# A change to a kernel

A Trainium2 kernel in raw Bass. Each change is traced through the code before it is run; then its result is given, and at the end why.

## The inputs

From the reference program:

~~~python
kernel_name = 'mk_dlrm_tower_d1_rec_r8_325c94'
~~~

The reference program's inputs, by name, type and shape:

~~~text
dense_ctx: float32 [2048, 16]
ids: int32 [2048, 40]
tbl_0: float32 [12500, 64]
tbl_1: float32 [1250, 64]
tbl_2: float32 [1250, 64]
tbl_3: float32 [125000, 64]
tbl_4: float32 [1250, 64]
tbl_5: float32 [12500, 64]
tbl_6: float32 [125000, 64]
tbl_7: float32 [1000, 64]
tbl_8: float32 [1000, 64]
tbl_9: float32 [125000, 64]
tbl_10: float32 [12500, 64]
tbl_11: float32 [1250, 64]
tbl_12: float32 [12500, 64]
tbl_13: float32 [1250, 64]
tbl_14: float32 [1000, 64]
tbl_15: float32 [1250, 64]
tbl_16: float32 [1250, 64]
tbl_17: float32 [1250, 64]
tbl_18: float32 [1250, 64]
tbl_19: float32 [1250, 64]
tbl_20: float32 [1000, 64]
tbl_21: float32 [1000, 64]
tbl_22: float32 [1250, 64]
tbl_23: float32 [1000, 64]
tbl_24: float32 [1250, 64]
tbl_25: float32 [12500, 64]
tbl_26: float32 [12500, 64]
tbl_27: float32 [1250, 64]
tbl_28: float32 [1250, 64]
tbl_29: float32 [12500, 64]
tbl_30: float32 [1250, 64]
tbl_31: float32 [1000, 64]
tbl_32: float32 [1000, 64]
tbl_33: float32 [1000, 64]
tbl_34: float32 [1000, 64]
tbl_35: float32 [1250, 64]
tbl_36: float32 [1250, 64]
tbl_37: float32 [1000, 64]
tbl_38: float32 [1000, 64]
tbl_39: float32 [1250, 64]
W_top1: float32 [796, 512]
b_top1: float32 [512]
W_top2: float32 [512, 256]
b_top2: float32 [256]
W_top3: float32 [256, 1]
L0_rec_W: float32 [780, 64, 64]
~~~

## The kernel

This version passes the check below.

~~~python
import concourse.bass as bass
import concourse.mybir as mybir
import numpy as np
from contextlib import ExitStack
B, F, D, DENSE = 2048, 40, 64, 16
N1, N2 = 512, 256
P128 = 128
GROUPS = 4
GB = B // GROUPS
TILES = GB // P128
PAIRS = F // 2
def unit_list():
    out = []
    for k in reversed(range(PAIRS)):
        out += [(k, jp) for jp in range(PAIRS - 1, k, -1)]
        if k % 2 == 0:
            out.append((k, k))
    return out
UNITS = unit_list()
NU = len(UNITS)
QUADS = NU // 2
ZT = 7
FIRST_QUADS = QUADS - 32 * (ZT // 2)
DENSE_ROW = 16
W_COLS = 2 * D
W_UNITS, W_SLOTS = 10, 3
W_LOADS = NU // W_UNITS
START = {}
for _n, (_k, _jp) in enumerate(UNITS):
    START.setdefault(_k, _n)
START[PAIRS - 1] = 0
def z_part(q):
    return (0, q) if q < FIRST_QUADS else (1 + (q - FIRST_QUADS) // 32, (q - FIRST_QUADS) % 32)
def part_end(p):
    return FIRST_QUADS + 32 * p
def z_place(block, half):
    part, at = z_part(block // 4)
    if part == 0:
        return 32 * (block % 4) + 2 * at + half, 0
    return 32 * (block % 4) + at, 2 * part - 1 + half
def unit_pairs(n):
    k, jp = UNITS[n]
    if k == jp:
        return [(0, 1, 2 * k, 2 * k + 1, False), (1, 0, 2 * k + 2, 2 * k + 3, True)]
    return [(b, h, 2 * k + b, 2 * jp + h, False) for b in range(2) for h in range(2)]
def z_slot(g, t):
    return ZT if t == 0 and g % 2 else t
U_SLOTS, P_SLOTS, STAGE_SLOTS = 3, 12, 6
BATCH = 2
PACE = 6.4
RAMP_UNITS, UNITS_PER_PAIR, PAIR_LEAD = 112, 10, 18
MLP_STEPS = N1 // P128 + N2 // P128 + 1
TOTAL = GROUPS * NU
def tr_at(m):
    g, r = divmod(m, PAIRS)
    if g == 0:
        first = START[PAIRS - 1 - r]
        return first - 0.5 + 0.01 * r if r < 9 else min(first - 4.5, PACE * m - 16)
    return RAMP_UNITS + UNITS_PER_PAIR * (m - PAIRS) + PAIR_LEAD + 0.3
def gather_after(m, i):
    if m < PAIRS:
        return 0
    return RAMP_UNITS + UNITS_PER_PAIR * (m - PAIRS) + i * UNITS_PER_PAIR // (2 * TILES)
def red_at(q):
    batch = 2 * q // BATCH
    return min((batch + 3) * BATCH - 0.5 + 0.0001 * (q % BATCH), TOTAL - 0.4 + 0.0001 * q)
def mlp_at(g, m):
    at = red_at((g + 1) * QUADS - 1)
    if g == GROUPS - 1:
        return at + 0.01 * (m + 1)
    return at + (m + 1) * BATCH + 0.1 + (BATCH if m >= 4 else 0) + (BATCH if m == 6 else 0)
def pe_order():
    steps = [(tr_at(m), ("tr", *divmod(m, PAIRS))) for m in range(GROUPS * PAIRS)]
    steps += [(n, ("main", *divmod(n, NU))) for n in range(TOTAL)]
    steps += [(red_at(q), ("red", *divmod(q, QUADS))) for q in range(GROUPS * QUADS)]
    steps += [(mlp_at(g, m), ("mlp", g, m)) for g in range(GROUPS) for m in range(MLP_STEPS)]
    return [s for _, s in sorted(steps, key=lambda x: x[0])]
PE_STEPS = pe_order()
U_USES = [s for s in PE_STEPS if s[0] != "red"]
U_AT = {s: k for k, s in enumerate(U_USES)}
ZP = 1 + ZT // 2
def act_order():
    steps = [(tr_at(m) + 0.001, ("v", *divmod(m, PAIRS))) for m in range(GROUPS * PAIRS)]
    steps += [(red_at(g * QUADS + part_end(p) - 1) + 0.001, ("z", g, p)) for g in range(GROUPS) for p in range(ZP)]
    steps += [(mlp_at(g, m) + 0.001, ("mlp", g, m)) for g in range(GROUPS) for m in range(MLP_STEPS)]
    return [s for _, s in sorted(steps, key=lambda x: x[0])]
def build(nc, ids, tables, dense_t, w_units, w1, b1, w2, b2, w3, y):
    fp32, i32 = mybir.dt.float32, mybir.dt.int32
    ALU = mybir.AluOpType
    ACT = mybir.ActivationFunctionType
    ctx = ExitStack()
    with ctx:
        def sb(name, shape, dt=fp32):
            return ctx.enter_context(nc.sbuf_tensor(name, shape, dt))
        def sem(name):
            return ctx.enter_context(nc.semaphore(name))
        V = sb("V", [P128, 2, PAIRS, GB])
        wf = sb("wf", [P128, W_SLOTS, W_UNITS * W_COLS])
        P = sb("P", [P128, P_SLOTS, 2, GB])
        z = sb("z", [P128, ZT + 1, GB])
        w1s = sb("w1s", [P128, ZT, N1])
        w2s = sb("w2s", [P128, N1 // P128, N2])
        w3s = sb("w3s", [P128, N2 // P128])
        b1s = sb("b1s", [P128, N1 // P128])
        b2s = sb("b2s", [P128, N2 // P128])
        h1 = sb("h1", [P128, N1 // P128, GB])
        h2 = sb("h2", [P128, N2 // P128, GB])
        ys = sb("ys", [P128, GB])
        stage = sb("stage", [P128, STAGE_SLOTS, TILES, P128])
        idx = sb("idx", [P128, GROUPS * TILES, F], i32)
        ident = sb("ident", [P128, P128])
        sel = sb("sel", [P128, 62])
        half = sb("half", [P128, 63])
        Ups = ctx.enter_context(nc.psum_tensor("Ups", [P128, U_SLOTS, 2, GB], fp32))
        Zps = ctx.enter_context(nc.psum_tensor("Zps", [P128, 2, GB], fp32))
        idx_loaded = sem("idx_loaded")
        consts_loaded = sem("consts_loaded")
        ident_zeroed = sem("ident_zeroed")
        ident_ready = sem("ident_ready")
        sel_zeroed = sem("sel_zeroed")
        sel_ready = sem("sel_ready")
        gathered = [sem(f"gathered{n}") for n in range(STAGE_SLOTS)]
        wf_loaded = [sem(f"wf_loaded{n}") for n in range(W_SLOTS)]
        dense_loaded = sem("dense_loaded")
        tr_done = sem("tr_done")
        main_done = sem("main_done")
        red_done = sem("red_done")
        mlp_done = sem("mlp_done")
        mul_done = sem("mul_done")
        v_done = sem("v_done")
        z_done = sem("z_done")
        mlp_out = sem("mlp_out")
        y_written = sem("y_written")
        block = ctx.enter_context(nc.Block())
        def wait(eng, s, value):
            if value > 0:
                eng.wait_ge(s, value)
        @block.sync
        def _(sp):
            sp.dma_start(idx[:, :, :], ids).then_inc(idx_loaded, 16)
            for c in range(GROUPS * W_LOADS):
                if c == W_SLOTS:
                    for dst, src in (
                        (w1s[:, :, :], w1),
                        (w2s[:, :, :], w2.rearrange("(k p) n -> p k n", p=P128)),
                        (w3s[:, :], w3),
                        (b1s[:, :], b1),
                        (b2s[:, :], b2),
                    ):
                        sp.dma_start(dst, src).then_inc(consts_loaded, 16)
                wait(sp, main_done, (c - W_SLOTS + 1) * W_UNITS)
                x = c % W_LOADS
                sp.dma_start(wf[:, c % W_SLOTS, :], w_units[:, x * W_UNITS * W_COLS:(x + 1) * W_UNITS * W_COLS]
                             ).then_inc(wf_loaded[c % W_SLOTS], 16)
            sp.wait_ge(y_written, 16 * GROUPS)
        @block.gpsimd
        def _(pool):
            pool.memset(ident[:, :], 0.0).then_inc(ident_zeroed, 1)
            pool.wait_ge(ident_zeroed, 1)
            pool.affine_select(out=ident[:, :], in_=ident[:, :], compare_op=ALU.not_equal, fill=1.0, base=0,
                               pattern=[[-1, P128]], channel_multiplier=1).then_inc(ident_ready, 1)
            pool.wait_ge(idx_loaded, 16)
            for m in range(GROUPS * PAIRS):
                g, r = divmod(m, PAIRS)
                wait(pool, tr_done, m - STAGE_SLOTS + 1)
                for t in range(TILES):
                    for f in range(2):
                        wait(pool, mul_done, gather_after(m, 2 * t + f))
                        field = 2 * (PAIRS - 1 - r) + f
                        pool.indirect_dma_start(
                            out=stage[:, m % STAGE_SLOTS, t, D * f:D * f + D], out_offset=None, in_=tables[field][:, :],
                            in_offset=bass.IndirectOffsetOnAxis(ap=idx[:, g * TILES + t, field:field + 1], axis=0),
                        ).then_inc(gathered[m % STAGE_SLOTS], 16)
        @block.scalar
        def _(act):
            for kind, g, x in act_order():
                if kind == "v":
                    m = g * PAIRS + x
                    slot = U_AT[("tr", g, x)] % U_SLOTS
                    act.wait_ge(tr_done, m + 1)
                    wait(act, mul_done, (g - 1) * NU)
                    act.copy(V[:, g % 2, PAIRS - 1 - x, :], Ups[:, slot, 0, :]).then_inc(v_done, 1)
                elif kind == "z":
                    act.wait_ge(red_done, g * QUADS + part_end(x))
                    if g and x:
                        act.wait_ge(mlp_done, (g - 1) * MLP_STEPS + 4)
                    if g > 1 and not x:
                        act.wait_ge(mlp_done, (g - 2) * MLP_STEPS + 4)
                    if x:
                        act.copy(z[:, 2 * x - 1:2 * x + 1, :], Zps[:, :, :]).then_inc(z_done, 1)
                    else:
                        act.copy(z[:, z_slot(g, 0), :], Zps[:, 0, :]).then_inc(z_done, 1)
                        act.wait_ge(z_done, g * ZP + 1)
                        act.dma_start(z[DENSE_ROW:DENSE_ROW + DENSE, z_slot(g, 0), :],
                                      dense_t[:, g * GB:(g + 1) * GB]).then_inc(dense_loaded, 16)
                else:
                    slot = U_AT[("mlp", g, x)] % U_SLOTS
                    if g == 0 and x == 0:
                        act.wait_ge(consts_loaded, 16 * 5)
                    act.wait_ge(mlp_done, g * MLP_STEPS + x + 1)
                    if x < 4:
                        act.activation(h1[:, x, :], Ups[:, slot, 0, :], ACT.Relu, bias=b1s[:, x:x + 1]
                                       ).then_inc(mlp_out, 1)
                    elif x < 6:
                        act.activation(h2[:, x - 4, :], Ups[:, slot, 0, :], ACT.Relu, bias=b2s[:, x - 4:x - 3]
                                       ).then_inc(mlp_out, 1)
                    else:
                        wait(act, y_written, 16 * g)
                        act.copy(ys[0:1, :], Ups[0:1, slot, 0, :]).then_inc(mlp_out, 1)
                        act.wait_ge(mlp_out, (g + 1) * MLP_STEPS)
                        act.dma_start(y[g * GB:(g + 1) * GB, :].rearrange("n o -> o n"), ys[0:1, :]
                                      ).then_inc(y_written, 16)
        @block.vector
        def _(dve):
            dve.memset(sel[:, :], 0.0).then_inc(sel_zeroed, 1)
            dve.wait_ge(sel_zeroed, 1)
            dve.memset(sel[0:D, 30:31], 1.0).then_inc(sel_ready, 1)
            dve.memset(sel[D:P128, 31:32], 1.0).then_inc(sel_ready, 1)
            dve.memset(half[:, :], 0.0).then_inc(sel_zeroed, 1)
            dve.wait_ge(sel_zeroed, 2)
            dve.memset(half[:, 31:32], 1.0).then_inc(sel_ready, 1)
            for n in range(TOTAL):
                g, x = divmod(n, NU)
                k, jp = UNITS[x]
                slot = U_AT[("main", g, x)] % U_SLOTS
                if k == jp:
                    v = V[:, g % 2, k:k + 2, :]
                else:
                    v = V[:, g % 2, jp:jp + 1, :].to_broadcast([P128, 2, GB])
                dve.wait_ge(main_done, n + 1)
                wait(dve, red_done, (n - P_SLOTS) // 2 + 1)
                dve.tensor_tensor(P[:, n % P_SLOTS, :, :], Ups[:, slot, :, :], v, ALU.mult).then_inc(mul_done, 1)
        @block.tensor
        def _(pe):
            pe.wait_ge(ident_ready, 1)
            pe.wait_ge(sel_ready, 3)
            def wait_slot(step):
                k = U_AT[step] - U_SLOTS
                if k < 0:
                    return
                kind, g, x = U_USES[k]
                if kind == "main":
                    pe.wait_ge(mul_done, g * NU + x + 1)
                elif kind == "tr":
                    pe.wait_ge(v_done, g * PAIRS + x + 1)
                else:
                    pe.wait_ge(mlp_out, g * MLP_STEPS + x + 1)
            for step in PE_STEPS:
                kind, g, x = step
                if kind != "red":
                    wait_slot(step)
                    slot = U_AT[step] % U_SLOTS
                if kind == "tr":
                    m = g * PAIRS + x
                    pe.wait_ge(gathered[m % STAGE_SLOTS], 16 * 2 * TILES * (m // STAGE_SLOTS + 1))
                    for t in range(TILES):
                        last = pe.transpose(Ups[:, slot, 0, P128 * t:P128 * (t + 1)], stage[:, m % STAGE_SLOTS, t, :],
                                            ident[:, :])
                    last.then_inc(tr_done, 1)
                elif kind == "main":
                    n = g * NU + x
                    k, jp = UNITS[x]
                    c, u = divmod(n, W_UNITS)
                    if u == 0:
                        pe.wait_ge(wf_loaded[c % W_SLOTS], 16 * (c // W_SLOTS + 1))
                    pe.wait_ge(v_done, g * PAIRS + PAIRS - k)
                    for strip in range(4):
                        for b in range(2):
                            rows, out = slice(D * b, D * b + D), slice(32 * strip, 32 * strip + 32)
                            pair = k + 1 if b and k == jp else k
                            at = u * W_COLS + 32 * strip
                            last = pe.matmul(Ups[out, slot, b, :], wf[rows, c % W_SLOTS, at:at + 32],
                                             V[rows, g % 2, pair, :], start=True, stop=True)
                    last.then_inc(main_done, 1)
                elif kind == "red":
                    part, at = z_part(x)
                    pe.wait_ge(mul_done, g * NU + 2 * x + 2)
                    if at == 0:
                        wait(pe, z_done, g * ZP + part)
                    for strip in range(4):
                        n = g * NU + 2 * x + strip // 2
                        out = slice(32 * strip, 32 * strip + 32)
                        start, stop = at == 0, x + 1 == part_end(part)
                        if part == 0:
                            last = pe.matmul(Zps[out, 0, :], sel[:, 30 - 2 * at:62 - 2 * at],
                                             P[:, n % P_SLOTS, strip % 2, :], start=start, stop=stop)
                            continue
                        for h in range(2):
                            rows = slice(D * h, D * h + D)
                            last = pe.matmul(Zps[out, h, :], half[rows, 31 - at:63 - at],
                                             P[rows, n % P_SLOTS, strip % 2, :], start=start, stop=stop)
                    last.then_inc(red_done, 1)
                elif x < 4:
                    if x == 0:
                        pe.wait_ge(consts_loaded, 16 * 5)
                        pe.wait_ge(dense_loaded, 16 * (g + 1))
                    for k in range(ZT):
                        if x == 0 and k in (0, ZT - 2):
                            pe.wait_ge(z_done, g * ZP + (ZP if k else ZP - 1))
                        last = pe.matmul(Ups[:, slot, 0, :], w1s[:, k, P128 * x:P128 * (x + 1)], z[:, z_slot(g, k), :],
                                         start=k == 0, stop=k == ZT - 1)
                    last.then_inc(mlp_done, 1)
                elif x < 6:
                    for k in range(4):
                        if x == 4:
                            pe.wait_ge(mlp_out, g * MLP_STEPS + k + 1)
                        last = pe.matmul(Ups[:, slot, 0, :], w2s[:, k, P128 * (x - 4):P128 * (x - 3)], h1[:, k, :],
                                         start=k == 0, stop=k == 3)
                    last.then_inc(mlp_done, 1)
                else:
                    for k in range(2):
                        pe.wait_ge(mlp_out, g * MLP_STEPS + 5 + k)
                        last = pe.matmul(Ups[0:1, slot, 0, :], w3s[:, k:k + 1], h2[:, k, :], start=k == 0, stop=k == 1)
                    last.then_inc(mlp_done, 1)
def kernel(**inputs):
    import concourse.bacc as bacc
    from concourse.bass_utils import run_bass_kernel_spmd
    W = np.asarray(inputs["L0_rec_W"])
    W1 = np.asarray(inputs["W_top1"])
    first = {}
    for i in range(F):
        first[i] = sum(F - 1 - a for a in range(i))
    wu = np.zeros((2, D, NU, 2, D), W.dtype)
    w1 = np.zeros((P128, ZT, N1), W1.dtype)
    for n in range(NU):
        for block, half, i, j, turned in unit_pairs(n):
            pair = first[i] + j - i - 1
            wu[block, :, n, half, :] = W[pair].T if turned else W[pair]
            row, tile = z_place(2 * n + block, half)
            w1[row, tile] = W1[pair]
    pairs = F * (F - 1) // 2
    w1[DENSE_ROW:DENSE_ROW + DENSE, 0] = W1[pairs:]
    arrays = {
        "ids": np.ascontiguousarray(np.asarray(inputs["ids"]).reshape(B // P128, P128, F).transpose(1, 0, 2)),
        "dense_t": np.ascontiguousarray(np.asarray(inputs["dense_ctx"]).T),
        "w_units": wu.reshape(P128, NU * W_COLS),
        "w1": w1,
        "b1": np.ascontiguousarray(np.asarray(inputs["b_top1"]).reshape(-1, P128).T),
        "w2": np.ascontiguousarray(inputs["W_top2"]),
        "b2": np.ascontiguousarray(np.asarray(inputs["b_top2"]).reshape(-1, P128).T),
        "w3": np.ascontiguousarray(np.asarray(inputs["W_top3"]).reshape(-1, P128).T),
    }
    for f in range(F):
        arrays[f"tbl_{f}"] = np.ascontiguousarray(inputs[f"tbl_{f}"])
    nc = bacc.Bacc("TRN2", target_bir_lowering=False, num_devices=1)
    t = {k: nc.dram_tensor(k, a.shape, mybir.dt.from_np(a.dtype), kind="ExternalInput").ap()
         for k, a in arrays.items()}
    y = nc.dram_tensor("y", [B, 1], mybir.dt.float32, kind="ExternalOutput").ap()
    build(nc, t["ids"], [t[f"tbl_{f}"] for f in range(F)], t["dense_t"], t["w_units"], t["w1"], t["b1"],
          t["w2"], t["b2"], t["w3"], y)
    r = run_bass_kernel_spmd(nc, [arrays], core_ids=[0])
    return r.results[0]["y"]
~~~

## The check

Each version is built for the chip and then run in the instruction-level simulator with its race detector on. The run must end, and the outputs must be finite and agree with the reference within bounds. A version can fail by a data race, a semaphore race, a deadlock, NaN or inf, wrong values, a read of memory that it has not written, or a refusal by the build. The simulator fills memory that was never written with NaN and refuses most reads of bytes that still belong to an earlier tile. The race detector takes semaphore waits and drains, with what follows from them, as order. Queue order serves between TensorE's matmuls and transposes, except in the row-tile case below; on another engine it does not order a compute instruction's write after an earlier compute instruction's read, whatever the distance. It also counts as data races, when nothing orders them, two engines on one PSUM bank and 32-partition quadrant, reads included; two matmuls from different row tiles of one tiling mode into one bank and quadrant; and two Pool instructions in which different Q7 cores both read or both write the same 16 partitions, the cores being counted from each operand's start partition. A wait on an engine's compute instruction covers its earlier compute instructions. Most reads of SBUF or PSUM bytes last written under another tensor's name are refused, padding included.

## Change 1, to the kernel above

~~~diff
--- before.py
+++ after.py
@@ -47,20 +47,20 @@
     return ZT if t == 0 and g % 2 else t
 U_SLOTS, P_SLOTS, STAGE_SLOTS = 3, 12, 6
 BATCH = 2
-PACE = 6.4
-RAMP_UNITS, UNITS_PER_PAIR, PAIR_LEAD = 112, 10, 18
+RAMP_UNITS, UNITS_PER_PAIR, PAIR_LEAD = 138, 10.4, 18
+RUN_PAIRS = 4
 MLP_STEPS = N1 // P128 + N2 // P128 + 1
 TOTAL = GROUPS * NU
 def tr_at(m):
     g, r = divmod(m, PAIRS)
     if g == 0:
         first = START[PAIRS - 1 - r]
-        return first - 0.5 + 0.01 * r if r < 9 else min(first - 4.5, PACE * m - 16)
+        return first - 0.5 + 0.01 * r if r < 9 else min(first - 4.5, 10.2 * r - 48)
     return RAMP_UNITS + UNITS_PER_PAIR * (m - PAIRS) + PAIR_LEAD + 0.3
 def gather_after(m, i):
     if m < PAIRS:
         return 0
-    return RAMP_UNITS + UNITS_PER_PAIR * (m - PAIRS) + i * UNITS_PER_PAIR // (2 * TILES)
+    return int(RAMP_UNITS + UNITS_PER_PAIR * (m - PAIRS + i / (2 * TILES)))
 def red_at(q):
     batch = 2 * q // BATCH
     return min((batch + 3) * BATCH - 0.5 + 0.0001 * (q % BATCH), TOTAL - 0.4 + 0.0001 * q)
@@ -114,6 +114,7 @@
         Ups = ctx.enter_context(nc.psum_tensor("Ups", [P128, U_SLOTS, 2, GB], fp32))
         Zps = ctx.enter_context(nc.psum_tensor("Zps", [P128, 2, GB], fp32))
         idx_loaded = sem("idx_loaded")
+        rested = sem("rested")
         consts_loaded = sem("consts_loaded")
         ident_zeroed = sem("ident_zeroed")
         ident_ready = sem("ident_ready")
@@ -131,6 +132,7 @@
         z_done = sem("z_done")
         mlp_out = sem("mlp_out")
         y_written = sem("y_written")
+        rest = ys[32:64, :]
         block = ctx.enter_context(nc.Block())
         def wait(eng, s, value):
             if value > 0:
@@ -160,6 +162,8 @@
             pool.affine_select(out=ident[:, :], in_=ident[:, :], compare_op=ALU.not_equal, fill=1.0, base=0,
                                pattern=[[-1, P128]], channel_multiplier=1).then_inc(ident_ready, 1)
             pool.wait_ge(idx_loaded, 16)
+            pool.wait_ge(ident_ready, 1)
+            rests = 0
             for m in range(GROUPS * PAIRS):
                 g, r = divmod(m, PAIRS)
                 wait(pool, tr_done, m - STAGE_SLOTS + 1)
@@ -171,6 +175,10 @@
                             out=stage[:, m % STAGE_SLOTS, t, D * f:D * f + D], out_offset=None, in_=tables[field][:, :],
                             in_offset=bass.IndirectOffsetOnAxis(ap=idx[:, g * TILES + t, field:field + 1], axis=0),
                         ).then_inc(gathered[m % STAGE_SLOTS], 16)
+                        if m >= RUN_PAIRS or (t, f) == (TILES - 1, 1):
+                            rests += 1
+                            pool.memset(rest, 0.0).then_inc(rested, 1)
+                            pool.wait_ge(rested, rests)
         @block.scalar
         def _(act):
             for kind, g, x in act_order():
~~~

### Trace

1. The diff, hunk by hunk.
 - Constants: `PACE` goes; `RAMP_UNITS` 112 to 138, `UNITS_PER_PAIR` 10 to 10.4, `RUN_PAIRS = 4` is new. `tr_at` for group 0 uses `10.2 * r - 48`; later groups keep their formula. `gather_after` becomes an `int(...)` of a float. These move the PE order, the ACT order, the Ups slot numbering and the Pool's `mul_done` thresholds.
 - A new semaphore `rested`.
 - A new view `rest = ys[32:64, :]`.
 - Pool: an added wait on `ident_ready` and a counter `rests`.
 - Pool: a memset of `rest` with a wait after a gather, for m >= 4 after every gather, otherwise after the last gather of the pair.

2. Is the memset of `rest` a legal, ordered write? It is fp32 in SBUF, partitions 32 to 63, on GpSimd, which may write SBUF. The only other accesses to `ys` are `act.copy(ys[0:1, :], ...)` and the DMA from `ys[0:1, :]`, both on partition 0. The bytes are disjoint. Nothing reads `rest`, so no unwritten read arises.

3. Can two Pool instructions meet on the same partitions? The Trainium skill's GPSIMD page says consecutive Pool instructions do not synchronise the cores. Counted from start partition 32, cores 0 and 1 write `rest`, whereas ident's rows 32 to 63 belong to cores 2 and 3. `pool.wait_ge(ident_ready, 1)` stands before the first memset and covers both the ident memset and the `affine_select`. Successive memsets are separated by `pool.wait_ge(rested, rests)`. The gathers write stage by DMA, not `rest`. This closes.

4. Does `rested` count properly? Only the Pool memsets increment it, by 1, and each wait asks for the running total: 1 at the first, then 2, and so on. For m = 0 to 3 there is one per pair, giving 4; from m = 4 there are 8 per pair, giving 4 + 76 * 8 = 612. One setter and one waiter, each wait met by exactly its predecessor's increment. No semaphore race.

5. Do the Pool's gather waits run ahead of what the PE can deliver? m = 20, i = 0: `int(138)` = 138. m = 20, i = 4: 138 + 5.2 = 143. m = 26, i = 0: 138 + 62.4 = 200; i = 7: 138 + 10.4 * 6.875 = 209.5, hence 209. The transpose for m = 26 sits at 138 + 62.4 + 18 + 0.3 = 218.7 on the PE scale, so mains up to 209 can be multiplied before it. For m = 20 and m = 26 that side holds.

6. The PE order for group 0. The unit list gives START: k = 18 at 0 (2 units), 17 at 2, 16 at 4, 15 at 8, 14 at 12, 13 at 18, 12 at 24, 11 at 32, 10 at 40, 9 at 50, 8 at 60, 7 at 72, 6 at 84, 5 at 98, 4 at 112, 3 at 128, 2 at 144, 1 at 162, 0 at 180. Does every group 0 transpose precede its first main? For r < 9 it is first - 0.5 + 0.01 r: r = 8 gives 31.58 against 32. r = 9: min(35.5, 43.8) = 35.5 against 40. r = 14: min(93.5, 94.8) = 93.5 against 98. r = 15: min(107.5, 105) = 105 against 112. r = 19: min(175.5, 145.8) = 145.8 against 180. All precede, and they remain in increasing m; m = 20 follows at 156.3.

7. The same question for group 1. The transpose of r is at 156.3 + 10.4 r, the first main that needs it at 200 + START[19 - r].
 - r = 0: 156.3, r = 1: 166.7, against 200.
 - r = 2: 177.1 against 202. r = 3: 187.5 against 204. r = 4: 197.9 against 208.
 - r = 5: 208.3 against 212.
 - r = 6, k = 13: 218.7 against 218. The transpose falls after the main.
 - r = 7, k = 12: 229.1 against 224. r = 8, k = 11: 239.5 against 232. Also after.
 The list index is rechecked: k = 18 takes 0 and 1, k = 17 takes 2 and 3, k = 16 takes 4 to 7, k = 15 takes 8 to 11, k = 14 takes five pairs and a diagonal, 12 to 17, so unit 18 is (13, 19). With the old constants r = 6 stood at 112 + 60 + 18.3 = 190.3, ahead of 218.

8. Does the main at 218 really wait for that transpose? Its line is `pe.wait_ge(v_done, g * PAIRS + PAIRS - k)`: 20 + 20 - 13 = 27. `v_done` is raised only by `act.copy(V[:, g % 2, PAIRS - 1 - x, :], ...)`, once per pair in order; the 27th increment is m = 26, that is (1, 6). That copy waits on `act.wait_ge(tr_done, m + 1)`, 27, and the 27th `tr_done` comes from the PE's ("tr", 1, 6). `PE_STEPS` is emitted in sorted order in one PE stream, with ("main", 1, 18) at 218 before ("tr", 1, 6) at 218.7. The wait sits in the PE's own stream ahead of the instruction that must satisfy it. PE stops at that wait with `v_done` at 26.

9. Could anything else unlock it? No other line increments `v_done` or `tr_done`. The PE's LDWEIGHTS pull-ahead, as the Trainium skill's TensorE page describes it, leaves MATMULs in program order, and a transpose is a MATMUL, so it cannot pass. ACT then waits at its v copy, DVE at `main_done` 219, and SP at `y_written`.

10. Remaining places, briefly. Ups slot reuse goes through `wait_slot`, computed from the new `U_AT` on PE, ACT and DVE alike, so slots stay consistent up to the stop. Stage reuse is still guarded by `wait(pool, tr_done, m - STAGE_SLOTS + 1)`; P reuse and the Zps handover are untouched. No race is found earlier in the run.

11. Weighing. The added memsets are disjoint and ordered. The retimed transposes of group 1 fall behind the main units that need them from r = 6 to r = 15, and this is fixed at build time by the sort, so it happens on every schedule. The forecast is a deadlock at unit 218, PE waiting for `v_done` 27.

Verdict before the run: it deadlocks (chance of passing: 3 in 100).

### Result

The version deadlocked.

~~~text
DeadlockException: Deadlock detected!
simulate(): machine quiescent with 39 timeline(s) still parked — deadlock:
  Core 0: PE waits for ACT, ACT waits for PE.
  Core 0: PE is stuck at I-9988 (Matmult, kernel.py:280): v_done (Sem122) is 26 and must be >= 27. AC
~~~

## Trying a fix

Steps 7 and 8 found this fault: PE stuck with `v_done` at 26, needing 27, is unit (13, 19) of group 1 at 218 ahead of its transpose at 218.7. The message is cut after that. A repair can cap both transpose positions and gather thresholds by first use.

~~~diff
--- before.py
+++ after.py
@@ -52,4 +52,8 @@
 MLP_STEPS = N1 // P128 + N2 // P128 + 1
 TOTAL = GROUPS * NU
+def pair_at(m):
+    g, r = divmod(m, PAIRS)
+    due = g * NU + START[PAIRS - 1 - r]
+    return min(RAMP_UNITS + UNITS_PER_PAIR * (m - PAIRS), due - PAIR_LEAD - 5)
 def tr_at(m):
     g, r = divmod(m, PAIRS)
@@ -57,9 +61,9 @@
         first = START[PAIRS - 1 - r]
         return first - 0.5 + 0.01 * r if r < 9 else min(first - 4.5, 10.2 * r - 48)
-    return RAMP_UNITS + UNITS_PER_PAIR * (m - PAIRS) + PAIR_LEAD + 0.3
+    return pair_at(m) + PAIR_LEAD + 0.3
 def gather_after(m, i):
     if m < PAIRS:
         return 0
-    return int(RAMP_UNITS + UNITS_PER_PAIR * (m - PAIRS + i / (2 * TILES)))
+    return int(pair_at(m) + i * UNITS_PER_PAIR / (2 * TILES))
 def red_at(q):
     batch = 2 * q // BATCH
~~~

Each later transpose now stands at least 4.7 units before its first main, and still in increasing m. A gather threshold exceeds `pair_at(m)` by at most 9.1, while the transpose stands 18.3 after it, so Pool never waits for a main behind that transpose. The PE, ACT and slot orders shift again, but all come from the same keys, and ACT still follows PE. A hidden fault in the added memsets is the remaining, small risk. Chance of passing: 92 in 100.

The patched version passed the check.

The pass confirms that the capped order completes, and that the added memsets held in it; the patched version was not run on a chip. The patch cures the fault. It gives up part of the 10.4 pace: in group 1 the cap moves r = 5 to 15 earlier, transposes and gather thresholds alike, and it binds in groups 2 and 3 too. No run tested the memset hunk alone.

## Why change 1 failed

The deciding rule is in the code: in one in-order stream, a wait placed before the transpose that alone can lead to its release. The old pace of 10 matched the average of 10 units per pair, so no later group lost lead: the smallest in groups 1 to 3 was 19.7. By the Trainium skill, TensorE pulls only LDWEIGHTS ahead and keeps MATMULs in program order, so a chip should hang too (not run).

The trace in hindsight. The forecast was right. Steps 7 and 8 decided it, and both hold.

Step 9 is false in one place: "and SP at `y_written`". SP still has weight loads to issue. For c = 24 it waits for `main_done` at (24 - 3 + 1) * 10 = 220, and only 218 mains have completed, so it parks there, well before the final wait. The cause is unaffected.

The trace named no second fault; the patched version keeps the Pool memsets and passed, which agrees with steps 2 to 4.

To carry over. When a change retunes numbers that a sort turns into one engine's instruction order, compare each producer's key with its first consumer's key for every index, in every group. Here the first indices had ample lead, and the order inverted only at the seventh transpose of the second group.
